# Softmax max-subtraction rows: one row per head, with the selector pattern built on the device through a DRAM scratch tensor

A Trainium2 kernel in raw Bass, reviewed for correctness before it was run.

## The reference

~~~python
import numpy as np
import jax
import jax.numpy as jnp
def _softmax(x, axis=-1):
    return jax.nn.softmax(x, axis=axis)
def _gelu(x):
    return jax.nn.gelu(x, approximate=True)
def _silu(x):
    return jax.nn.silu(x)
def _sigmoid(x):
    return jax.nn.sigmoid(x)
def _layernorm(x, axis=-1, eps=1e-05):
    m = jnp.mean(x, axis=axis, keepdims=True)
    v = jnp.var(x, axis=axis, keepdims=True)
    return (x - m) / jnp.sqrt(v + eps)
def _scatter_add(tgt, idx, src, axis=0):
    return tgt.at[idx].add(src)
def _segment_sum(src, seg, n):
    return jax.ops.segment_sum(src, seg, n)
kernel_name = 'mk_flamingo_gated_d1_seqx_r8_5738bb'
def setup_inputs(seed: int=0):
    np.random.seed(seed)
    _w = jnp.asarray
    def _rec_inputs():
        import jax
        import jax.numpy as jnp
        _rk = jax.random.key(seed)
        x = 7.22e-05 + 1 * jax.random.normal(jax.random.fold_in(_rk, 1), (32, 128, 128), jnp.float32)
        _lenS = 128 - jax.random.randint(jax.random.fold_in(_rk, 7), (32,), 0, max(1, 128 // 4) + 1, jnp.int32)
        _lenS2 = 77 - jax.random.randint(jax.random.fold_in(_rk, 8), (32,), 0, max(1, 77 // 4) + 1, jnp.int32)
        _ctx_1024P = jax.random.normal(jax.random.fold_in(_rk, 11), (32, 16, 128), jnp.float32)
        _ctx_1024c = jax.random.dirichlet(jax.random.fold_in(_rk, 511), 0.3 * jnp.ones((16,), jnp.float32), (32, 77))
        _ctx_1024t = jnp.einsum('bsk,bkd->bsd', _ctx_1024c, _ctx_1024P)
        _ctx_1024t = _ctx_1024t * jax.lax.rsqrt(jnp.mean(jnp.square(_ctx_1024t)) + 1e-12) * 0.953939
        ctx_1024 = 4.13588e-05 + 0.999923 * (_ctx_1024t + 0.3 * jax.random.normal(jax.random.fold_in(_rk, 611), (32, 77, 128), jnp.float32))
        _g = jax.random.normal(jax.random.fold_in(_rk, 9001), (2, 1), jnp.float32)
        _g = jnp.sign(_g) * jnp.maximum(jnp.abs(_g), 1.0) + (_g == 0) * 1.0
        g_xattn = _g[0]
        g_ffn = _g[1]
        return (x, ctx_1024, g_xattn, g_ffn)
    x, ctx_1024, g_xattn, g_ffn = _rec_inputs()
    def _L0_xattn_setup():
        import jax, jax.numpy as jnp
        import numpy as np
        D_MODEL = 128
        H = 16
        D_K = D_MODEL // H
        key = jax.random.key(seed)
        ks = jax.random.split(key, 7)
        B, S = (4, 256)
        q = jax.random.normal(ks[0], (B, S, D_MODEL), dtype=jnp.float32)
        k = jax.random.normal(ks[1], (B, S, D_MODEL), dtype=jnp.float32)
        v = jax.random.normal(ks[2], (B, S, D_MODEL), dtype=jnp.float32)
        scale = 1.0 / np.sqrt(D_MODEL)
        w_q = jax.random.normal(ks[3], (D_MODEL, D_MODEL), dtype=jnp.float32) * scale
        w_k = jax.random.normal(ks[4], (D_MODEL, D_MODEL), dtype=jnp.float32) * scale
        w_v = jax.random.normal(ks[5], (D_MODEL, D_MODEL), dtype=jnp.float32) * scale
        w_o = jax.random.normal(ks[6], (D_MODEL, D_MODEL), dtype=jnp.float32) * scale
        return {'q': q, 'k': k, 'v': v, 'w_q': w_q, 'w_k': w_k, 'w_v': w_v, 'w_o': w_o}
    _L0_xattn_all = _L0_xattn_setup()
    _L0_xattn_in = {k: v for k, v in _L0_xattn_all.items() if k in ('w_q', 'w_k', 'w_v', 'w_o')}
    del _L0_xattn_all
    def _L0_ffn_setup():
        import jax, jax.numpy as jnp
        import numpy as np
        D_MODEL = 128
        D_FF = 512
        NUM_M = 2
        E_ROUTER = 8 * NUM_M - 1
        D_FF_R = D_FF // NUM_M
        TOP_K = NUM_M * 2 - 1
        B, T = (2, 256)
        def _expert_stack(x, W1, b1, W2, b2):
            h = jax.nn.gelu(jnp.einsum('btd,edf->ebtf', x, W1) + b1[:, None, None, :], approximate=False)
            return jnp.einsum('ebtf,efd->ebtd', h, W2) + b2[:, None, None, :]
        key = jax.random.key(seed)
        ks = jax.random.split(key, 12)
        s = lambda fan_in: 1.0 / np.sqrt(fan_in)
        x = jax.random.normal(ks[0], (B, T, D_MODEL), dtype=jnp.float32)
        sW1 = jax.random.uniform(ks[1], (1, D_MODEL, D_FF), jnp.float32, -s(D_MODEL), s(D_MODEL))
        sb1 = jax.random.uniform(ks[2], (1, D_FF), jnp.float32, -s(D_MODEL), s(D_MODEL))
        sW2 = jax.random.uniform(ks[3], (1, D_FF, D_MODEL), jnp.float32, -s(D_FF), s(D_FF))
        sb2 = jax.random.uniform(ks[4], (1, D_MODEL), jnp.float32, -s(D_FF), s(D_FF))
        rW1 = jax.random.uniform(ks[5], (E_ROUTER, D_MODEL, D_FF_R), jnp.float32, -s(D_MODEL), s(D_MODEL))
        rb1 = jax.random.uniform(ks[6], (E_ROUTER, D_FF_R), jnp.float32, -s(D_MODEL), s(D_MODEL))
        rW2 = jax.random.uniform(ks[7], (E_ROUTER, D_FF_R, D_MODEL), jnp.float32, -s(D_FF_R), s(D_FF_R))
        rb2 = jax.random.uniform(ks[8], (E_ROUTER, D_MODEL), jnp.float32, -s(D_FF_R), s(D_FF_R))
        gW = jax.random.uniform(ks[9], (D_MODEL, E_ROUTER), jnp.float32, -s(D_MODEL), s(D_MODEL))
        gb = jax.random.uniform(ks[10], (E_ROUTER,), jnp.float32, -s(D_MODEL), s(D_MODEL))
        return {'x': x, 'sW1': sW1, 'sb1': sb1, 'sW2': sW2, 'sb2': sb2, 'rW1': rW1, 'rb1': rb1, 'rW2': rW2, 'rb2': rb2, 'gW': gW, 'gb': gb}
    _L0_ffn_all = _L0_ffn_setup()
    _L0_ffn_in = {k: v for k, v in _L0_ffn_all.items() if k in ('sW1', 'sb1', 'sW2', 'sb2', 'rW1', 'rb1', 'rW2', 'rb2', 'gW', 'gb')}
    del _L0_ffn_all
    return {'x': x, 'ctx_1024': ctx_1024, 'g_xattn': g_xattn, 'g_ffn': g_ffn, 'L0_xattn_w_q': _L0_xattn_in['w_q'], 'L0_xattn_w_k': _L0_xattn_in['w_k'], 'L0_xattn_w_v': _L0_xattn_in['w_v'], 'L0_xattn_w_o': _L0_xattn_in['w_o'], 'L0_ffn_sW1': _L0_ffn_in['sW1'], 'L0_ffn_sb1': _L0_ffn_in['sb1'], 'L0_ffn_sW2': _L0_ffn_in['sW2'], 'L0_ffn_sb2': _L0_ffn_in['sb2'], 'L0_ffn_rW1': _L0_ffn_in['rW1'], 'L0_ffn_rb1': _L0_ffn_in['rb1'], 'L0_ffn_rW2': _L0_ffn_in['rW2'], 'L0_ffn_rb2': _L0_ffn_in['rb2'], 'L0_ffn_gW': _L0_ffn_in['gW'], 'L0_ffn_gb': _L0_ffn_in['gb']}
def reference(x, ctx_1024, g_xattn, g_ffn, L0_xattn_w_q, L0_xattn_w_k, L0_xattn_w_v, L0_xattn_w_o, L0_ffn_sW1, L0_ffn_sb1, L0_ffn_sW2, L0_ffn_sb2, L0_ffn_rW1, L0_ffn_rb1, L0_ffn_rW2, L0_ffn_rb2, L0_ffn_gW, L0_ffn_gb):
    import jax
    import jax.numpy as jnp
    def _L0_xattn_ref(q, k, v, w_q, w_k, w_v, w_o):
        import jax, jax.numpy as jnp
        import numpy as np
        D_MODEL = 128
        H = 16
        D_K = D_MODEL // H
        B, S, _ = q.shape
        def proj(x, w):
            y = jnp.einsum('bsd,ed->bse', x, w)
            return y.reshape(B, -1, H, D_K).transpose(0, 2, 1, 3)
        query = proj(q, w_q)
        key_ = proj(k, w_k)
        value = proj(v, w_v)
        scores = jnp.einsum('bhqd,bhkd->bhqk', query, key_) / jnp.sqrt(jnp.float32(D_K))
        attn = jax.nn.softmax(scores, axis=-1)
        x = jnp.einsum('bhqk,bhkd->bhqd', attn, value)
        x = x.transpose(0, 2, 1, 3).reshape(B, S, H * D_K)
        return jnp.einsum('bsd,ed->bse', x, w_o)
    def _L0_ffn_ref(x, sW1, sb1, sW2, sb2, rW1, rb1, rW2, rb2, gW, gb):
        import jax, jax.numpy as jnp
        import numpy as np
        D_MODEL = 128
        D_FF = 512
        NUM_M = 2
        E_ROUTER = 8 * NUM_M - 1
        D_FF_R = D_FF // NUM_M
        TOP_K = NUM_M * 2 - 1
        B, T = (2, 256)
        def _expert_stack(x, W1, b1, W2, b2):
            h = jax.nn.gelu(jnp.einsum('btd,edf->ebtf', x, W1) + b1[:, None, None, :], approximate=False)
            return jnp.einsum('ebtf,efd->ebtd', h, W2) + b2[:, None, None, :]
        shared_enc = _expert_stack(x, sW1, sb1, sW2, sb2).sum(0)
        weights = jax.nn.softmax(x @ gW + gb, axis=-1)
        topv, topi = jax.lax.top_k(weights, TOP_K)
        gated = (jax.nn.one_hot(topi, E_ROUTER, dtype=weights.dtype) * topv[..., None]).sum(axis=-2)
        router_out = _expert_stack(x, rW1, rb1, rW2, rb2)
        router_enc = jnp.einsum('ebtd,bte->btd', router_out, gated)
        return shared_enc + router_enc + x
    x = x + jnp.tanh(g_xattn[0]) * _L0_xattn_ref(_layernorm(x, axis=-1), ctx_1024, ctx_1024, L0_xattn_w_q, L0_xattn_w_k, L0_xattn_w_v, L0_xattn_w_o)
    x = x + jnp.tanh(g_ffn[0]) * _L0_ffn_ref(_layernorm(x, axis=-1), L0_ffn_sW1, L0_ffn_sb1, L0_ffn_sW2, L0_ffn_sb2, L0_ffn_rW1, L0_ffn_rb1, L0_ffn_rW2, L0_ffn_rb2, L0_ffn_gW, L0_ffn_gb)
    return x
_drawn_inputs = setup_inputs
def setup_inputs(seed=0):
    import zlib
    import numpy as np
    out = dict(_drawn_inputs(seed))
    spreads = {}
    factors = {'L0_ffn_rb1': 3.745}
    for name, (base, spread) in spreads.items():
        noise = np.random.default_rng([zlib.crc32(name.encode()), seed]).standard_normal(out[name].shape)
        drawn = base * np.exp(spread * noise) if base else spread * noise
        out[name] = jnp.asarray(drawn.astype(out[name].dtype))
    for name, factor in factors.items():
        out[name] = (out[name] * factor).astype(out[name].dtype)
    return out
~~~

## The kernel before

This version passed the check below.

Parts that the change does not touch are left out, as marked.

~~~python
import math
from contextlib import ExitStack
import concourse.bass as bass
from concourse import mybir
P = 128
F32 = mybir.dt.float32
F32R = mybir.dt.float32r
I32 = mybir.dt.int32
U32 = mybir.dt.uint32
ALU = mybir.AluOpType
ACT = mybir.ActivationFunctionType
AX = mybir.AxisListType
EPS = 1e-5
def flamingo_kernel(nc, x, ctxT, g_xattn, g_ffn, wqT, wkT, wvT, woT, w1_chunks, b1_cols, sW2, packs, b2, sb2,
                    gW, gb, ident, picks, consts, out):
    B, S, D = x.shape
    KP = ctxT.shape[1] // B
    KV = KP - 1
    H, DK = 16, 8
    HQ = 4
    HG = H // HQ
    GR = HQ * DK
    KS = 3 * GR
    KT = KS + HQ
    QIN, KIN = 4 * 16, 3 * HQ * 16
    GB = 4
    NG = B // GB
    GT = GB * S
    GK = GB * KP
    EP = gW.shape[1]
    E = EP - 1
    NCH = w1_chunks.shape[1]
    CR, CS = 2, 4
    K = 3
    SCALE = float(DK) ** -0.5
    HALF = NG // 2
    BT = HALF * GT
    BLK = 256
    BC = BLK // P
    NB = BT * K // BLK + E - 1
    NU = 2 * NB
    NW = -(-NB // 3)
    NX = NY = 4
    AREA = 4096
    SPARE = (E - 1) * AREA + BT + 2 * BLK
    HALF_ROWS = (E + 1) * AREA
    WPK = packs.shape[2]
    VP = 64
    ROUTE = 13
    PIECES = -(-NCH // 4)
    TABLE_AT = HALF * GB + 9
    xd = nc.dram_tensor("rows_by_expert", [2 * HALF_ROWS, D], F32)
    qd = nc.dram_tensor("q_split", [2, P, 2, GT], F32)
    kd = nc.dram_tensor("k_split", [2, P, 2, GK], F32)
    yd = [nc.dram_tensor(f"outs_by_block{h}", [NB * BLK, D], F32) for h in range(2)]
    with ExitStack() as ctx:
        def sb(name, shape, dt=F32):
            return ctx.enter_context(nc.sbuf_tensor(name, shape, dt))
        def sem(name):
            return ctx.enter_context(nc.semaphore(name))
        x_all = sb("x_all", [P, B, D])
        xn2_all = sb("xn2_all", [P, B, D])
        ctx_buf = sb("ctx_buf", [P, 2, GK])
        w_qT, w_kT, w_vT, w_oT = (sb(n, [P, P]) for n in ("w_qT", "w_kT", "w_vT", "w_oT"))
        w1 = sb("w1", [P, 2, NCH, P], F32R)
# ... lines 66 to 85 left out
        ident_sb = sb("ident_sb", [P, P])
        ident_r = sb("ident_r", [P, P], F32R)
        half_pow = sb("half_pow", [P, GB])
        euler = sb("euler", [P, 1])
        gelu_probe = sb("gelu_probe", [P, 2])
        gates = sb("gates", [P, 2])
        tanh_g = sb("tanh_g", [P, 2])
        zeros = sb("zeros", [P, 4 * D])
        stats1 = sb("stats1", [P, GB, 6])
        stats2 = sb("stats2", [P, 2 * GB, 6])
        mv1, mv2 = (sb(n, [P, GB, 2]) for n in ("mv1", "mv2"))
        var1, rstd1, shift1, var2, rstd2, shift2 = (sb(n, [P, GB]) for n in ("var1", "rstd1", "shift1", "var2", "rstd2", "shift2"))
        zero_rows = sb("zero_rows", [P, P], F32R)
        xn = sb("xn", [P, GB, D])
        xnT = sb("xnT", [P, GT])
        q_parts = sb("q_parts", [P, 2, GT], F32R)
        k_parts = sb("k_parts", [P, 2, GK], F32R)
        q_stack = sb("q_stack", [P, 2, HG, GT], F32R)
        k_heads = sb("k_heads", [P, 2, HG, HQ, GB, KP], F32R)
        w1_ring = sb("w1_ring", [P, NX, 2, CR, P], F32R)
        max_cols = sb("max_cols", [P, 2, H], F32R)
        v_pad = sb("v_pad", [P, 2, GB * H // 2 * VP])
        probs = sb("probs", [P, 2, H * S])
        oT = sb("oT", [P, 2, 2 * S])
        r_den = sb("r_den", [P, H // 2, 2])
# ... lines 111 to 130 left out
        block_at = sb("block_at", [P, 3 * NW])
        block_code = sb("block_code", [1, 3 * NW])
        block_pair = sb("block_pair", [1, NW])
        block_words = sb("block_words", [1, 2 * NW], I32)
        block_expert = sb("block_expert", [1, 2 * 3 * NW], I32)
        pad_row = sb("pad_row", [1, 2 * E], I32)
        moved = sb("moved", [P, 2, E])
        where = sb("where", [P, GB * HALF // 2, K, E])
        move = sb("move", [P, GB * HALF // 2, K])
        back_row = sb("back_row", [P, NG, GB * K], I32)
        k_flat = k_heads[:].rearrange("p u g h b k -> p (u g h b k)")
        s_hi, s_lo = ([k_flat[:, 2 * m * GT + r * GT:2 * m * GT + (r + 1) * GT] for r in range(2)] for m in range(2))
        picks_raw = xn2_all[KS:KT, 0:10, :].rearrange("p t d -> p (t d)")[:, 0:HQ * GK]
        picks_r = w1_ring[KS:KT].rearrange("p r m c f -> p (r m c f)")[:, 0:HQ * GK]
        w1_now = [w1_ring[:, r] for r in range(NX)]
        q_flat = q_parts[:].rearrange("p m t -> p (m t)")
        xs_hi, xs_lo = ([q_flat[:, (2 * m + r) * BLK:(2 * m + r + 1) * BLK] for r in range(2)] for m in range(2))
        raw_flat = w_raw[:].rearrange("p r c f -> p (r c f)")
        x_rows = [raw_flat[:, r * BLK:(r + 1) * BLK].rearrange("p (c d) -> p c d", c=BC) for r in range(NX)]
        pack_now = [xn[:].rearrange("p b d -> p (b d)")[:, 0:WPK], xnT[:, 0:WPK], k_parts[:].bitcast(F32).rearrange("p m k -> p (m k)")[:, 0:WPK],
                    ctx_buf[:].rearrange("p u k -> p (u k)")[:, 0:WPK]]
        p_flat = probs[:].rearrange("p r t -> p (r t)")
        b2_all = p_flat[:, 0:E * D]
        y_flat = p_flat[:, H * S:2 * H * S]
        y_rows = [y_flat[:, r * BLK:(r + 1) * BLK].rearrange("p (c d) -> p c d", c=BC) for r in range(NY)]
        hid = [y_flat[:, (NY + r * CR) * BLK:(NY + (r + 1) * CR) * BLK].rearrange("p (c t) -> p c t", c=CR) for r in range(2)]
        hid_s = [p_flat[:, r * CS * GT:(r + 1) * CS * GT].rearrange("p (c t) -> p c t", c=CS) for r in range(2)]
        v_flat = v_pad[:].rearrange("p u c -> p (u c)")
        GBACK = GB * K * D
        back_k = k_flat[:, 4 * GT:4 * GT + 5 * GBACK].bitcast(F32)
        back_q = q_stack[:].bitcast(F32).rearrange("p u g t -> p (u g t)")
        back = [b.rearrange("p (m d) -> p m d", m=GB * K) for b in [v_flat[:, r * GBACK:(r + 1) * GBACK] for r in range(2)]
                + [back_k[:, r * GBACK:(r + 1) * GBACK] for r in range(5)] + [back_q[:, 0:GBACK]]]
        mixed = v_flat[:, 2 * GBACK:2 * GBACK + GT].rearrange("p (b d) -> p b d", b=GB)
        psum = ctx.enter_context(nc.psum_tensor("psum", [P, 8, 512], F32))
        s_ps = [psum[:, 0, :], psum[:, 1, :]]
        st_ps = [psum[:, 2, :], psum[:, 3, :]]
        m_ps = psum[0:HQ, 4, :]
        a_ps = psum[:, 6, :]
        t_ps = psum[:, 7, 0:2 * S]
        onT_ps = psum[:, 7, 2 * S:3 * S]
        y_ps = psum[:, 7, 3 * S:4 * S]
        t_heads = t_ps.rearrange("q (s c) -> q s c", c=32)
        w_in = sem("w_in")
        k_weight_in = sem("k_weight_in")
        gate_in = sem("gate_in")
        b2_in = sem("b2_in")
        moe_in = sem("moe_in")
        x_in = [sem(f"x{g}_in") for g in range(NG)]
        ctx_in = [sem(f"ctx{u}_in") for u in range(2)]
# ... lines 181 to 188 left out
        last_in = [sem(f"last{b}_in") for b in range(GB)]
        pads_in = [sem(f"pads{h}_in") for h in range(2)]
        spare_in = sem("spare_in")
        q0_in = [sem(f"q0_{b}_in") for b in range(GB)]
        q00_in = [sem(f"q00_{hg}_in") for hg in range(HG)]
        q_zeroed = sem("q_zeroed")
        k0_rest_in = sem("k0_rest_in")
        q_sent = sem("q_sent")
        k_sent = sem("k_sent")
        pads_ready = sem("pads_ready")
        zeroed = sem("zeroed")
        v_zeroed = sem("v_zeroed")
        picks_raw_in = sem("picks_raw_in")
        picks_round = sem("picks_round")
        picks_in = [sem(f"picks{u}_in") for u in range(2)]
        k_zeroed = sem("k_zeroed")
        probs_zeroed = [sem(f"probs{u}_zeroed") for u in range(2)]
        id_ready = sem("id_ready")
        tanh_done = sem("tanh_done")
        small_split = sem("small_split")
        sb2_scaled = sem("sb2_scaled")
        ln1_step = sem("ln1_step")
        ln1_rstd = sem("ln1_rstd")
        shift1_ready = sem("shift1_ready")
        xn_ready = sem("xn_ready")
        xT_done = sem("xT_done")
# ... lines 215 to 285 left out
        MOE_IN = 6 * 16
# ... lines 287 to 298 left out
        def _(sp):
            def load_x(g):
                sp.dma_start(x_all[:, g * GB:(g + 1) * GB, :], x[g * GB:(g + 1) * GB, :, :].rearrange("b t d -> t b d")).then_inc(x_in[g], 16)
            def load_ctx(g):
                if g >= 2:
                    sp.wait_ge(v_done, g - 1)
                sp.dma_start(ctx_buf[:, g % 2, :], ctxT[:, g * GK:(g + 1) * GK]).then_inc(ctx_in[g % 2], 16)
            def send_k(g):
                sp.wait_ge(k_lo_ready, g + 1)
                if g >= 2:
                    sp.wait_ge(k_in[g % 2], k_loaded(g - 2))
                if g == 2:
                    sp.wait_ge(k0_rest_in, HQ * 16)
                sp.dma_start(kd[g % 2], k_parts[:].bitcast(F32)).then_inc(k_sent, 16)
            def load_k(g, first, end):
# ... lines 314 to 316 left out
                for n in range(first, end):
                    r, hh = divmod(n, HQ)
                    sp.dma_start(k_heads[r * GR + hh * DK:r * GR + (hh + 1) * DK, g % 2, :, hh].bitcast(F32).rearrange("p g b k -> p g (b k)"),
                                 kd[g % 2].rearrange("(g h p) m c -> m h p g c", g=HG, h=HQ)[r // 2, hh]).then_inc(k_in[g % 2], 16)
            def send_q(g):
                sp.wait_ge(q_lo_ready, g + 1)
                if g == 2:
                    for b in range(1, GB):
                        sp.wait_ge(q0_in[b], 3 * 16)
                elif g >= 3:
                    sp.wait_ge(q_in[g % 2], q_loaded(g - 2))
                sp.dma_start(qd[g % 2], q_parts[:].bitcast(F32)).then_inc(q_sent, 16)
            def zero_q(g, done):
                sp.dma_start(q_stack[KS:KT, g % 2].bitcast(F32).rearrange("p g (b s) -> p (g b) s", b=GB), zero_rows[KS:KT, :].bitcast(F32).unsqueeze(1).broadcast_to([HQ, HG * GB, S])
                             ).then_inc(done, 16)
            def direct_q(hg):
                for r, m in enumerate((0, 1, 0)):
                    sp.dma_start(q_stack[r * GR:(r + 1) * GR, 0, hg, 0:S].bitcast(F32), q_parts[hg * GR:(hg + 1) * GR, m, 0:S].bitcast(F32)).then_inc(q00_in[hg], 16)
            def first_q(b):
                sp.wait_ge(q_sent, 16)
                for r, m in enumerate((0, 1, 0)):
                    sp.dma_start(q_stack[r * GR:(r + 1) * GR, 0, :, b * S:(b + 1) * S].bitcast(F32), qd[0].rearrange("(g p) m t -> m p g t", g=HG)[m, :, :, b * S:(b + 1) * S]
                                 ).then_inc(q0_in[b], 16)
            def load_q(g):
                if g >= 2:
                    sp.wait_ge(st_done, (g - 1) * GB * HG)
                if g >= 2:
# ... lines 344 to 351 left out
            def pad_rows(h, e):
                row = sp.value_load(pad_row[0:1, h * E + e:h * E + e + 1], min_val=0, max_val=2 * HALF_ROWS - BLK)
                sp.dma_start(xd[bass.ds(row, BLK), :].rearrange("(p c) d -> p (c d)", c=BC), zeros[:, 0:BC * D]).then_inc(pads_in[h], 16)
            codes = {}
            def load_rows(u):
# ... lines 357 to 372 left out
                             ).then_inc(rows_in[u % NX], 16)
            def load_pack(u):
                if u == 0:
                    sp.wait_ge(xT_done, NG)
                    sp.wait_ge(q_done, NG)
                    sp.wait_ge(v_done, NG)
                    sp.wait_ge(k_sent, NG * 16)
                if u >= NX:
                    sp.wait_ge(l2_done, u - NX + 1)
                sp.dma_start(pack_now[u % NX], packs[bass.ds(codes[u] // (AREA // BLK), 1), :, :].rearrange("e p f -> p (e f)")).then_inc(pack_in[u % NX], 16)
            load_x(0)
            load_ctx(0)
            sp.dma_start(picks_raw, picks).then_inc(picks_raw_in, 16)
            for dst, src in ((w_kT, wkT), (ident_sb, ident)):
                sp.dma_start(dst[:], src).then_inc(k_weight_in, 16)
            load_x(1)
            sp.dma_start(w_qT[:], wqT).then_inc(w_in, 16)
            load_ctx(1)
            for dst, src in ((w_vT, wvT), (w_oT, woT)):
                sp.dma_start(dst[:], src).then_inc(w_in, 16)
            sp.dma_start(gates[:, 0:1], g_xattn.rearrange("(a b) -> a b", a=1).partition_broadcast(P)).then_inc(gate_in, 16)
            sp.dma_start(gates[:, 1:2], g_ffn.rearrange("(a b) -> a b", a=1).partition_broadcast(P)).then_inc(gate_in, 16)
            def load_picks(u):
                sp.wait_ge(picks_round, 1)
                sp.dma_start(k_heads[KS:KT, u].bitcast(F32).rearrange("p g h b k -> p g (h b k)"), picks_r.bitcast(F32).unsqueeze(1).broadcast_to([HQ, HG, HQ * GK])
                             ).then_inc(picks_in[u], 16)
            send_k(0)
            sp.wait_ge(k_zeroed, 1)
            load_picks(0)
            load_k(0, 0, 6)
            sp.wait_ge(q_lo_ready, 1)
            for hg in range(2, HG):
                direct_q(hg)
            send_k(1)
            load_x(2)
            first_q(1)
            sp.wait_ge(k_zeroed, 2)
            load_picks(1)
            first_q(2)
# ... lines 412 to 469 left out
            for b in range(GB):
                sp.wait_ge(combined, (NG - 1) * K + (b + 1) * K)
                sp.dma_start(out[B - GB + b, :, :], x_all[:, B - GB + b, :]).then_inc(out_done, 16)
            sp.wait_ge(out_done, (NG - 1 + GB) * 16)
        @block.gpsimd
        def _(pool):
            pool.memset(half_pow[:], -0.5)
            pool.memset(euler[:], math.e)
            pool.memset(zeros[:], 0.0).then_inc(zeroed, 1)
            pool.memset(chosen[:].bitcast(F32), 0.0)
            pool.memset(seen[:].bitcast(F32), 0.0)
            pool.memset(ones_r[:].bitcast(F32), 1.0).then_inc(zeroed, 1)
            pool.wait_ge(zeroed, 2)
            nc.gpsimd.tensor_copy(zero_rows[:], zeros[:, 0:P]).then_inc(zeroed, 1)
            def pow1(g):
                pool.wait_ge(ln1_step, 3 * g + 3)
                if g >= 1:
                    pool.wait_ge(xn_ready, g * GB)
                nc.gpsimd.tensor_tensor(rstd1[:], var1[:], half_pow[:], ALU.pow).then_inc(ln1_rstd, 1)
            def pow2(r):
                pool.wait_ge(ln2_step, 2 * r + 2)
                if r >= 1:
                    pool.wait_ge(xn2_ready, r * GB)
                nc.gpsimd.tensor_tensor(rstd2[:], var2[:], half_pow[:], ALU.pow).then_inc(ln2_rstd, 1)
            def scatter(r, first, end):
                half = r // HALF
                if first == 0:
                    pool.wait_ge(rows_placed, r + 1)
                for m in range(first, end):
                    nc.gpsimd.indirect_dma_start(xd[:, :], bass.IndirectOffsetOnAxis(ap=row_of[:, r, m:m + 1], axis=0),
                                                 xn2_all[:, r * GB + m // K, :], None).then_inc(scattered[half], 16)
            def trail_w1(p):
                chunks = slice(p * 4, min(p * 4 + 4, NCH))
# ... lines 503 to 505 left out
                if p + 2 < PIECES:
                    ends = min(p * 4 + 12, NCH)
                    pool.wait_ge(w1_ready, p + 1)
                    nc.gpsimd.dma_start(w_raw[:, p % 2, 0:ends - p * 4 - 8, :], w1_chunks[:, p * 4 + 8:ends, :]).then_inc(w_raw_next[p % 2], 16)
            pool.memset(k_heads[:, 0, 0:2].bitcast(F32), 0.0)
            pow1(0)
            pool.memset(k_heads[:, 0, 2:HG].bitcast(F32), 0.0).then_inc(k_zeroed, 1)
            pool.wait_ge(k_zeroed, 1)
            pool.memset(q_stack[KS:P].bitcast(F32), 0.0).then_inc(q_zeroed, 1)
            pool.wait_ge(q_zeroed, 1)
            pow1(1)
            pool.wait_ge(k_sent, 16)
            for hh in range(HQ):
                pool.dma_start(k_heads[2 * GR + hh * DK:2 * GR + (hh + 1) * DK, 0, :, hh].bitcast(F32).rearrange("p g b k -> p g (b k)"),
                               kd[0].rearrange("(g h p) m c -> m h p g c", g=HG, h=HQ)[1, hh]).then_inc(k0_rest_in, 16)
            pool.wait_ge(ln1_rstd, 2)
            pool.memset(k_heads[:, 1].bitcast(F32), 0.0).then_inc(k_zeroed, 1)
            pool.wait_ge(k_zeroed, 2)
            pool.memset(probs[P // 2:P, 1], 0.0).then_inc(probs_zeroed[1], 1)
# ... lines 525 to 547 left out
            def gather(n):
# ... lines 549 to 561 left out
                nc.gpsimd.indirect_dma_start(back[j][:, k * GB + b, :], None, yd[half][:, :],
                                             bass.IndirectOffsetOnAxis(ap=back_row[:, j, b * K + k:b * K + k + 1], axis=0)).then_inc(back_in[j] if j < NG - 1 else last_in[b], 16)
            def pow_logits(r, first, end):
                pool.wait_ge(route_step, r * ROUTE + 4)
# ... lines 566 to 590 left out
        def _(act):
            def lead_k(g):
                act.wait_ge(k_done, g + 1)
                if g >= 1:
                    act.wait_ge(k_sent, g * 16)
                nc.scalar.activation(k_parts[:, 0, :], front_bank(g, 0)[:, 0:GK], ACT.Copy).then_inc(k_hi_ready, 1)
            def xT_leaves(g):
                act.wait_ge(xT_done, g + 1)
                nc.scalar.activation(xnT[:], front_bank(g, 1), ACT.Copy).then_inc(xT_out, 1)
            def lead_q(g):
                act.wait_ge(q_done, g + 1)
                if g >= 1:
                    act.wait_ge(q_sent, g * 16)
                if g == 1:
                    for hg in range(HG):
                        act.wait_ge(q00_in[hg], 3 * 16)
                nc.scalar.activation(q_parts[:, 0, :], front_bank(g, 2), ACT.Copy).then_inc(q_hi_ready, 1)
            def apply1(g, first, end):
                act.wait_ge(shift1_ready, g + 1)
# ... lines 610 to 616 left out
                for b in range(first, end):
                    ins = nc.scalar.activation(xn2_all[:, r * GB + b, :], x_all[:, r * GB + b, :], ACT.Identity, bias=shift2[:, b:b + 1], scale=rstd2[:, b:b + 1])
                ins.then_inc(xn2_ready, end - first)
            def lead_x2(r):
                act.wait_ge(x2T_done, r + 1)
                nc.scalar.activation(x2_hi[:], psum[:, 5, :], ACT.Copy).then_inc(x2_hi_ready, 1)
            def exp_logits(r):
                act.wait_ge(route_step, r * ROUTE + 4)
                nc.scalar.activation(expd[:], shifted[:], ACT.Exp).then_inc(soft_exp, 1)
            def max_rows(n):
                act.wait_ge(mT_done, n + 1)
                b, u = n % GB, n // GB % 2
                nc.scalar.activation(q_stack[KS:KT, u, :, b * S:(b + 1) * S], m_ps.rearrange("h (g s) -> h g s", g=HG), ACT.Copy).then_inc(m_ready, 1)
            def exps(n, hg):
                act.wait_ge(st_done, n * HG + hg + 1)
                if n < 2 and hg == 0:
                    act.wait_ge(probs_zeroed[n], 1)
                if hg == 0 and n >= 2:
                    act.wait_ge(av_done, n - 1)
                nc.scalar.activation(probs[0:KV, n % 2, hg * 512:(hg + 1) * 512], st_ps[hg % 2][0:KV, :], ACT.Exp, scale=SCALE).then_inc(exp_done, 1)
            def oT_leaves(n):
                act.wait_ge(av_done, n + 1)
                if n >= 2:
                    act.wait_ge(t1_done, n - 1)
                nc.scalar.activation(oT[:, n % 2, :], a_ps[:, 0:2 * S], ACT.Copy).then_inc(oT_ready, 1)
            def onT_leaves(n):
                act.wait_ge(t2_done, n + 1)
                if n >= 2:
                    act.wait_ge(wo_done, n - 1)
                nc.scalar.activation(onT[:, n % 2, :], onT_ps, ACT.Copy).then_inc(onT_ready, 1)
            def lead_w1(p):
                chunks = slice(p * 4, min(p * 4 + 4, NCH))
                act.wait_ge(w_raw_in[p % 2] if p < 2 else w_raw_next[p % 2], max(p // 2, 1) * 16)
                nc.scalar.activation(w1[:, 0, chunks, :], w_raw[:, p % 2, 0:chunks.stop - p * 4, :], ACT.Copy).then_inc(w1_lead, 1)
            act.wait_ge(picks_raw_in, 16)
            nc.scalar.activation(picks_r, picks_raw, ACT.Copy).then_inc(picks_round, 1)
            apply1(0, 0, GB)
            lead_k(0)
            xT_leaves(0)
            act.wait_ge(k_sent, 16)
            act.wait_ge(k_zeroed, 1)
            for hh in range(2, HQ):
                act.dma_start(k_heads[GR + hh * DK:GR + (hh + 1) * DK, 0, :, hh].bitcast(F32).rearrange("p g b k -> p g (b k)"),
                              kd[0].rearrange("(g h p) m c -> m h p g c", g=HG, h=HQ)[0, hh]).then_inc(k_in[0], 16)
            lead_q(0)
            lead_k(1)
            act.wait_ge(q_lo_ready, 1)
            for hg in range(2):
                for r, m in enumerate((0, 1, 0)):
                    act.dma_start(q_stack[r * GR:(r + 1) * GR, 0, hg, 0:S].bitcast(F32), q_parts[hg * GR:(hg + 1) * GR, m, 0:S].bitcast(F32)).then_inc(q00_in[hg], 16)
            act.dma_start(qd[0], q_parts[:].bitcast(F32)).then_inc(q_sent, 16)
            apply1(1, 0, GB)
            nc.scalar.activation(ident_r[:], ident_sb[:], ACT.Copy).then_inc(id_ready, 1)
            xT_leaves(1)
            act.wait_ge(gate_in, 32)
# ... lines 672 to 709 left out
            def lead_rows(u):
                act.wait_ge(turned, u + 1)
                if u >= 2:
                    act.wait_ge(l1_done, (u - 1) * CR)
                nc.scalar.activation(xs_hi[u % 2], psum[:, u % 2, 0:BLK], ACT.Copy).then_inc(xs_hi_ready, 1)
            def gelu(u):
                if u >= 2:
# ... lines 717 to 722 left out
            def pad_rows(h, e):
                row = act.value_load(pad_row[0:1, h * E + e:h * E + e + 1], min_val=0, max_val=2 * HALF_ROWS - BLK)
                act.dma_start(xd[bass.ds(row, BLK), :].rearrange("(p c) d -> p (c d)", c=BC), zeros[:, 0:BC * D]).then_inc(pads_in[h], 16)
            lead_rows(0)
            lead_rows(1)
# ... lines 728 to 745 left out
            def lead_shared(j):
                act.wait_ge(s_turned, j + 1)
                if j >= 2:
                    act.wait_ge(s_l1, (j - 1) * CS)
                nc.scalar.activation(s_hi[j % 2], psum[:, j % 2, :], ACT.Copy).then_inc(s_hi_ready, 1)
            def gelu_shared(j):
                if j >= 2:
# ... lines 753 to 759 left out
                for c in range(CS):
                    act.wait_ge(s_l1, j * CS + c + 1)
                    nc.scalar.activation(hid_s[j % 2][:, c, :], psum[:, (2, 3, 5, 7)[c], :], ACT.Gelu, bias=b1c[:, c:c + 1]).then_inc(s_gelu, 1)
            lead_shared(0)
            lead_shared(1)
# ... lines 765 to 769 left out
        def _(dve):
# ... lines 771 to 777 left out
            def var1_of(g):
# ... lines 779 to 782 left out
                dve.wait_ge(ln1_step, 3 * g + 2)
                nc.vector.tensor_scalar(var1[:], mv1[:, :, 1:2].rearrange("p b a -> p (b a)"), EPS, None, ALU.add).then_inc(ln1_step, 1)
            def shift1_of(g):
                dve.wait_ge(ln1_rstd, g + 1)
# ... lines 787 to 789 left out
            def trail_k(g):
                dve.wait_ge(k_hi_ready, g + 1)
                nc.vector.tensor_tensor(k_parts[:, 1, :], front_bank(g, 0)[:, 0:GK], k_parts[:, 0, :].bitcast(F32), ALU.subtract).then_inc(k_lo_ready, 1)
            def trail_q(g):
                dve.wait_ge(q_hi_ready, g + 1)
# ... lines 795 to 801 left out
            def maxima(n, hg):
                if hg == 0 and n >= 2:
                    dve.wait_ge(mT_done, n - 1)
                dve.wait_ge(s_done, n * HG + hg + 1)
                nc.vector.tensor_reduce(max_cols[:, n % 2, hg * HQ:(hg + 1) * HQ],
# ... lines 807 to 1117 left out
            def trail_shared(j):
                dve.wait_ge(s_hi_ready, j + 1)
                nc.vector.tensor_tensor(s_lo[j % 2], psum[:, j % 2, :], s_hi[j % 2].bitcast(F32), ALU.subtract).then_inc(s_lo_ready, 1)
            def add_shared(j):
                dve.wait_ge(s_l2, j + 1)
                if j >= 1:
                    dve.wait_ge(s_added, j)
                group = slice(j * GB, (j + 1) * GB)
                nc.vector.tensor_tensor(mixed, psum[:, 4 + j % 2 * 2, :].rearrange("p (b d) -> p b d", b=GB), xn2_all[:, group, :], ALU.add).then_inc(s_mixed, 1)
                dve.wait_ge(s_mixed, j + 1)
                if j == 0:
# ... lines 1129 to 1142 left out
        def _(pe):
            def front_k(g):
                pe.wait_ge(ctx_in[g % 2], (g // 2 + 1) * 16)
                if g >= 2:
                    pe.wait_ge(q_lo_ready, g + 1)
                nc.tensor.matmul(front_bank(g, 0)[:, 0:GK], w_kT[:], ctx_buf[:, g % 2, :], start=True, stop=True).then_inc(k_done, 1)
            def front_x(g):
                pe.wait_ge(xn_ready, (g + 1) * GB)
# ... lines 1151 to 1157 left out
            def front_q(g):
                pe.wait_ge(xT_out, g + 1)
                if g == 1:
                    pe.wait_ge(q_lo_ready, 1)
                nc.tensor.matmul(front_bank(g, 2), w_qT[:], xnT[:], start=True, stop=True).then_inc(q_done, 1)
            def front_v(g):
                if g == 1:
# ... lines 1165 to 1173 left out
            def scores(n, hg):
# ... lines 1175 to 1184 left out
                if b == 0 and hg == 0:
                    pe.wait_ge(k_in[g % 2], k_loaded(g))
                    if g == 0:
                        pe.wait_ge(k0_rest_in, HQ * 16)
                if n == 0:
                    pe.wait_ge(q00_in[hg], 3 * 16)
                elif g == 0 and hg == 0:
                    pe.wait_ge(q0_in[b], 3 * 16)
                if n * HG + hg >= 2:
                    pe.wait_ge(max_done, n * HG + hg - 1)
                nc.tensor.matmul(s_ps[hg % 2][:, 0:HQ * KP].rearrange("q (h k) -> q h k", h=HQ), q_stack[:, g % 2, hg, b * S:(b + 1) * S],
                                 k_heads[:, g % 2, hg, :, b], start=True, stop=True).then_inc(s_done, 1)
            def turn_max(n):
                pe.wait_ge(max_done, n * HG + HG)
                if n == 0:
                    pe.wait_ge(v_out, 1)
                else:
                    pe.wait_ge(m_ready, n)
                for hg in range(HG):
                    ins = nc.tensor.matmul(m_ps[:, hg * S:(hg + 1) * S], max_cols[:, n % 2, hg * HQ:(hg + 1) * HQ], ident_r[:], start=True, stop=True)
                ins.then_inc(mT_done, 1)
            def scores_t(n, hg):
                b, g = n % GB, n // GB
                if hg == 0:
                    pe.wait_ge(m_ready, n + 1)
                if n * HG + hg >= 2:
                    pe.wait_ge(exp_done, n * HG + hg - 1)
                for hh in range(HQ):
                    ins = nc.tensor.matmul(st_ps[hg % 2][0:KV, hh * S:(hh + 1) * S], k_heads[:, g % 2, hg, hh, b, 0:KV],
                                           q_stack[:, g % 2, hg, b * S:(b + 1) * S], start=True, stop=True)
                ins.then_inc(st_done, 1)
            def values(n):
                b, g = n % GB, n // GB
# ... lines 1218 to 1243 left out
            def project(n):
                pe.wait_ge(onT_ready, n + 1)
                nc.tensor.matmul(y_ps, onT[:, n % 2, :], w_oT[:], start=True, stop=True).then_inc(wo_done, 1)
            def turn_x2(r):
                pe.wait_ge(xn2_ready, (r + 1) * GB)
# ... lines 1249 to 1281 left out
            def table(h, step):
                ps = table_ps
                if step == 0:
                    pe.wait_ge(route_step, (HALF * (h + 1) - 1) * ROUTE + 12)
                    nc.tensor.matmul(ps[0:2, 16:16 + EP], ones_r[:, 0:2], seen[:, (h + 1) * HALF, :], start=True, stop=True)
                    nc.tensor.matmul(ps[0:EP, 0:2], seen[:, (h + 1) * HALF, :], ones_r[:, 0:2], start=True, stop=True).then_inc(counted, 1)
                elif step == 1:
                    pe.wait_ge(counts_out, h + 1)
                    nc.tensor.matmul(ps[:, 2:4], expert_rows, counts[:], start=True, stop=True).then_inc(expanded, 1)
                elif step == 2:
                    pe.wait_ge(filled_out, h + 1)
                    nc.tensor.matmul(ps[:, 4:6], after, filled[:], start=True, stop=True).then_inc(slotted, 1)
                else:
                    pe.wait_ge(at_ready, h + 1)
                    nc.tensor.matmul(ps[0:1, 32:32 + 3 * NW], row_vals, block_at[:], start=True, stop=True)
                    nc.tensor.matmul(ps[0:1, 72:72 + 3 * NW], expert_vals, block_at[:], start=True, stop=True)
                    nc.tensor.matmul(ps[:, 112:112 + E], filled[:, 0:1].broadcast_to([P, P]), before, start=True, stop=True).then_inc(table_done, 1)
            pe.wait_ge(k_weight_in, 2 * 16)
            front_k(0)
# ... lines 1301 to 1318 left out
            def layer1(u):
                pe.wait_ge(xs_lo_ready, u + 1)
                pe.wait_ge(staged, u + 1)
                for c in range(CR):
# ... lines 1323 to 1326 left out
                    nc.tensor.matmul(ps, w1_now[u % NX][:, 0, c, :], xs_lo[u % 2], start=False, stop=False)
                    nc.tensor.matmul(ps, w1_now[u % NX][:, 1, c, :], xs_hi[u % 2], start=False, stop=True).then_inc(l1_done, 1)
            def layer2(u):
                pe.wait_ge(gelu_done, (u + 1) * CR)
# ... lines 1331 to 1337 left out
            for t in range(B):
# ... lines 1339 to 1380 left out
                if o == 2 and g >= 2:
                    if g == 2:
                        pe.wait_ge(zeroed, 2)
                    ranks(g - 2)
                if o == 3 and g >= 1:
# ... lines 1386 to 1425 left out
            def layer1_shared(j):
                pe.wait_ge(s_lo_ready, j + 1)
                for c in range(CS):
# ... lines 1429 to 1434 left out
                    nc.tensor.matmul(ps, w1[:, 0, c, :], s_lo[j % 2], start=False, stop=False)
                    nc.tensor.matmul(ps, w1[:, 1, c, :], s_hi[j % 2], start=False, stop=True).then_inc(s_l1, 1)
            def layer2_shared(j):
                pe.wait_ge(s_gelu, (j + 1) * CS)
# ... lines 1439 to 1445 left out
                                               w2_shared[:, c, :], start=c == 0, stop=c == CS - 1)
                ins.then_inc(s_l2, 1)
            turn_shared(0)
            turn_shared(1)
            layer1_shared(0)
            for j in range(NG):
                if j + 2 < NG:
                    turn_shared(j + 2)
                if j + 1 < NG:
                    layer1_shared(j + 1)
                layer2_shared(j)
_INS = ["x", "ctxT", "g_xattn", "g_ffn", "wqT", "wkT", "wvT", "woT", "w1_chunks", "b1_cols", "sW2", "packs", "b2", "sb2",
        "gW", "gb", "ident", "picks", "consts"]
def kernel(**inputs):
    import numpy as np
    import concourse.bacc as bacc
    from concourse.bass_utils import run_bass_kernel_spmd
    data = {k.replace("L0_xattn_", "").replace("L0_ffn_", ""): np.asarray(v) for k, v in inputs.items()}
    ctx = data.pop("ctx_1024")
    ctx = np.concatenate([ctx, ctx[:, -1:]], axis=1)
    data["ctxT"] = ctx.transpose(2, 0, 1).reshape(ctx.shape[2], -1)
    for n in "qkvo":
        data[f"w{n}T"] = data.pop(f"w_{n}").T
    d = data["sW1"].shape[1]
    experts = data["gW"].shape[1]
    data["w1_chunks"] = np.concatenate([w.reshape(len(w), d, -1, P).transpose(1, 0, 2, 3).reshape(d, -1, P) for w in (data["sW1"], data["rW1"])], axis=1)
    data["sW2"] = data["sW2"].reshape(-1, d)
    data["b1_cols"] = np.concatenate([b.reshape(-1, P) for b in (data["sb1"], data["rb1"])]).T
    w2 = data["rW2"].reshape(experts, 2, P, d).transpose(0, 2, 1, 3).reshape(experts, P, 2 * d)
    data["b2"] = data["rb2"].reshape(-1)
    b1 = data["rb1"].reshape(experts, 2, P).transpose(0, 2, 1)
    data["packs"] = np.concatenate([w2, b1], axis=2)
    data["packs"] = np.concatenate([data["packs"], np.zeros_like(data["packs"][:1])])
    data["ident"] = np.eye(P, dtype=np.float32)
    rows = np.arange(P)
    heads = np.arange(4)[None]
    data["picks"] = np.repeat(-1.0 * (rows[:4, None] == heads), 4 * ctx.shape[1], axis=1).astype(np.float32)
    data["gW"] = np.concatenate([data["gW"], np.zeros((d, 1), np.float32)], axis=1)
    half = data["x"].shape[0] * data["x"].shape[1] // 2
    size = 256
    per = half // size
    blocks = -(-(half * 3 // size + experts - 1) // 3) * 3
    real = rows < experts * per
    after = rows[:, None] < rows[None]
    expert_rows = (rows[:, None] == rows[None] // per) & real[None] & (rows[:, None] < experts)
    iota = np.broadcast_to(np.arange(experts), (P, experts))
    before = rows[:, None] // per < np.arange(experts)[None]
    floor = np.where(real, rows % per * size, 1 << 24)
    area = 4096
# ... lines 1495 to 1500 left out
    for name in _INS:
        a = np.ascontiguousarray(data[name])
        arrays[f"in_{name}"] = a
        args.append(nc.dram_tensor(f"in_{name}", a.shape, mybir.dt.from_np(a.dtype), kind="ExternalInput").ap())
    shape = data["x"].shape
    args.append(nc.dram_tensor("out_0", shape, F32, kind="ExternalOutput").ap())
# ... lines 1507 to 1510 left out
~~~

## The change

The change gives each of the 16 heads its own row in the stacked contraction, so one matmul transposes all the row maxima and one activation copies them into every head group of `q_stack`. The matching -1 selector in `k_heads` is no longer an input. A DRAM scratch `pd` is zero-filled, its diagonal blocks are overwritten with -1 from a small memset tile, and the result is loaded into both `k_heads` buffers. This removes three small matmuls per sequence, the `picks` input and the ACT rounding copy at the start of the kernel.

~~~diff
--- before.py
+++ after.py
@@ -11,18 +11,18 @@
 ACT = mybir.ActivationFunctionType
 AX = mybir.AxisListType
 EPS = 1e-5
 def flamingo_kernel(nc, x, ctxT, g_xattn, g_ffn, wqT, wkT, wvT, woT, w1_chunks, b1_cols, sW2, packs, b2, sb2,
-                    gW, gb, ident, picks, consts, out):
+                    gW, gb, ident, consts, out):
     B, S, D = x.shape
     KP = ctxT.shape[1] // B
     KV = KP - 1
     H, DK = 16, 8
     HQ = 4
     HG = H // HQ
     GR = HQ * DK
     KS = 3 * GR
-    KT = KS + HQ
+    KT = KS + H
     QIN, KIN = 4 * 16, 3 * HQ * 16
     GB = 4
     NG = B // GB
     GT = GB * S
@@ -49,8 +49,9 @@
     ROUTE = 13
     PIECES = -(-NCH // 4)
     TABLE_AT = HALF * GB + 9
     xd = nc.dram_tensor("rows_by_expert", [2 * HALF_ROWS, D], F32)
+    pd = nc.dram_tensor("max_picks", [H * (H + 1) * GK], F32)
     qd = nc.dram_tensor("q_split", [2, P, 2, GT], F32)
     kd = nc.dram_tensor("k_split", [2, P, 2, GK], F32)
     yd = [nc.dram_tensor(f"outs_by_block{h}", [NB * BLK, D], F32) for h in range(2)]
     with ExitStack() as ctx:
@@ -94,9 +95,9 @@
         stats1 = sb("stats1", [P, GB, 6])
         stats2 = sb("stats2", [P, 2 * GB, 6])
         mv1, mv2 = (sb(n, [P, GB, 2]) for n in ("mv1", "mv2"))
         var1, rstd1, shift1, var2, rstd2, shift2 = (sb(n, [P, GB]) for n in ("var1", "rstd1", "shift1", "var2", "rstd2", "shift2"))
-        zero_rows = sb("zero_rows", [P, P], F32R)
+        zero_rows = sb("zero_rows", [P, GT], F32R)
         xn = sb("xn", [P, GB, D])
         xnT = sb("xnT", [P, GT])
         q_parts = sb("q_parts", [P, 2, GT], F32R)
         k_parts = sb("k_parts", [P, 2, GK], F32R)
@@ -139,10 +140,9 @@
         move = sb("move", [P, GB * HALF // 2, K])
         back_row = sb("back_row", [P, NG, GB * K], I32)
         k_flat = k_heads[:].rearrange("p u g h b k -> p (u g h b k)")
         s_hi, s_lo = ([k_flat[:, 2 * m * GT + r * GT:2 * m * GT + (r + 1) * GT] for r in range(2)] for m in range(2))
-        picks_raw = xn2_all[KS:KT, 0:10, :].rearrange("p t d -> p (t d)")[:, 0:HQ * GK]
-        picks_r = w1_ring[KS:KT].rearrange("p r m c f -> p (r m c f)")[:, 0:HQ * GK]
+        minus = w1_ring[0:H].rearrange("p r m c f -> p (r m c f)")[:, 0:GK]
         w1_now = [w1_ring[:, r] for r in range(NX)]
         q_flat = q_parts[:].rearrange("p m t -> p (m t)")
         xs_hi, xs_lo = ([q_flat[:, (2 * m + r) * BLK:(2 * m + r + 1) * BLK] for r in range(2)] for m in range(2))
         raw_flat = w_raw[:].rearrange("p r c f -> p (r c f)")
@@ -164,9 +164,9 @@
         mixed = v_flat[:, 2 * GBACK:2 * GBACK + GT].rearrange("p (b d) -> p b d", b=GB)
         psum = ctx.enter_context(nc.psum_tensor("psum", [P, 8, 512], F32))
         s_ps = [psum[:, 0, :], psum[:, 1, :]]
         st_ps = [psum[:, 2, :], psum[:, 3, :]]
-        m_ps = psum[0:HQ, 4, :]
+        m_ps = psum[0:H, 4, 0:S]
         a_ps = psum[:, 6, :]
         t_ps = psum[:, 7, 0:2 * S]
         onT_ps = psum[:, 7, 2 * S:3 * S]
         y_ps = psum[:, 7, 3 * S:4 * S]
@@ -197,10 +197,10 @@
         k_sent = sem("k_sent")
         pads_ready = sem("pads_ready")
         zeroed = sem("zeroed")
         v_zeroed = sem("v_zeroed")
-        picks_raw_in = sem("picks_raw_in")
-        picks_round = sem("picks_round")
+        picks_zeroed = sem("picks_zeroed")
+        picks_laid = sem("picks_laid")
         picks_in = [sem(f"picks{u}_in") for u in range(2)]
         k_zeroed = sem("k_zeroed")
         probs_zeroed = [sem(f"probs{u}_zeroed") for u in range(2)]
         id_ready = sem("id_ready")
@@ -326,10 +326,9 @@
                 elif g >= 3:
                     sp.wait_ge(q_in[g % 2], q_loaded(g - 2))
                 sp.dma_start(qd[g % 2], q_parts[:].bitcast(F32)).then_inc(q_sent, 16)
             def zero_q(g, done):
-                sp.dma_start(q_stack[KS:KT, g % 2].bitcast(F32).rearrange("p g (b s) -> p (g b) s", b=GB), zero_rows[KS:KT, :].bitcast(F32).unsqueeze(1).broadcast_to([HQ, HG * GB, S])
-                             ).then_inc(done, 16)
+                sp.dma_start(q_stack[KS:KT, g % 2].bitcast(F32), zero_rows[KS:KT, :].bitcast(F32).unsqueeze(1).broadcast_to([H, HG, GT])).then_inc(done, 16)
             def direct_q(hg):
                 for r, m in enumerate((0, 1, 0)):
                     sp.dma_start(q_stack[r * GR:(r + 1) * GR, 0, hg, 0:S].bitcast(F32), q_parts[hg * GR:(hg + 1) * GR, m, 0:S].bitcast(F32)).then_inc(q00_in[hg], 16)
             def first_q(b):
@@ -381,22 +380,26 @@
                     sp.wait_ge(l2_done, u - NX + 1)
                 sp.dma_start(pack_now[u % NX], packs[bass.ds(codes[u] // (AREA // BLK), 1), :, :].rearrange("e p f -> p (e f)")).then_inc(pack_in[u % NX], 16)
             load_x(0)
             load_ctx(0)
-            sp.dma_start(picks_raw, picks).then_inc(picks_raw_in, 16)
             for dst, src in ((w_kT, wkT), (ident_sb, ident)):
                 sp.dma_start(dst[:], src).then_inc(k_weight_in, 16)
+            sp.wait_ge(zeroed, 3)
+            sp.dma_start(pd[0:H * H * GK].rearrange("(p c k) -> p c k", p=P, k=GK), zero_rows[:, 0:GK].bitcast(F32).unsqueeze(1).broadcast_to([P, H * H // P, GK])
+                         ).then_inc(picks_zeroed, 16)
             load_x(1)
             sp.dma_start(w_qT[:], wqT).then_inc(w_in, 16)
             load_ctx(1)
             for dst, src in ((w_vT, wvT), (w_oT, woT)):
                 sp.dma_start(dst[:], src).then_inc(w_in, 16)
             sp.dma_start(gates[:, 0:1], g_xattn.rearrange("(a b) -> a b", a=1).partition_broadcast(P)).then_inc(gate_in, 16)
             sp.dma_start(gates[:, 1:2], g_ffn.rearrange("(a b) -> a b", a=1).partition_broadcast(P)).then_inc(gate_in, 16)
             def load_picks(u):
-                sp.wait_ge(picks_round, 1)
-                sp.dma_start(k_heads[KS:KT, u].bitcast(F32).rearrange("p g h b k -> p g (h b k)"), picks_r.bitcast(F32).unsqueeze(1).broadcast_to([HQ, HG, HQ * GK])
+                sp.wait_ge(picks_laid, 16)
+                sp.dma_start(k_heads[KS:KT, u].bitcast(F32).rearrange("p g h b k -> p (g h b k)"), pd[0:H * H * GK].rearrange("(h c) -> h c", h=H)
                              ).then_inc(picks_in[u], 16)
+            sp.wait_ge(picks_zeroed, 16)
+            sp.dma_start(pd[:].rearrange("(h c) -> h c", h=H)[:, 0:GK], minus.bitcast(F32)).then_inc(picks_laid, 16)
             send_k(0)
             sp.wait_ge(k_zeroed, 1)
             load_picks(0)
             load_k(0, 0, 6)
@@ -478,10 +481,11 @@
             pool.memset(zeros[:], 0.0).then_inc(zeroed, 1)
             pool.memset(chosen[:].bitcast(F32), 0.0)
             pool.memset(seen[:].bitcast(F32), 0.0)
             pool.memset(ones_r[:].bitcast(F32), 1.0).then_inc(zeroed, 1)
-            pool.wait_ge(zeroed, 2)
-            nc.gpsimd.tensor_copy(zero_rows[:], zeros[:, 0:P]).then_inc(zeroed, 1)
+            pool.memset(minus.bitcast(F32), -1.0)
+            pool.memset(zero_rows[:].bitcast(F32), 0.0).then_inc(zeroed, 1)
+            pool.wait_ge(zeroed, 3)
             def pow1(g):
                 pool.wait_ge(ln1_step, 3 * g + 3)
                 if g >= 1:
                     pool.wait_ge(xn_ready, g * GB)
@@ -625,9 +629,9 @@
                 nc.scalar.activation(expd[:], shifted[:], ACT.Exp).then_inc(soft_exp, 1)
             def max_rows(n):
                 act.wait_ge(mT_done, n + 1)
                 b, u = n % GB, n // GB % 2
-                nc.scalar.activation(q_stack[KS:KT, u, :, b * S:(b + 1) * S], m_ps.rearrange("h (g s) -> h g s", g=HG), ACT.Copy).then_inc(m_ready, 1)
+                nc.scalar.activation(q_stack[KS:KT, u, :, b * S:(b + 1) * S], m_ps.unsqueeze(1).broadcast_to([H, HG, S]), ACT.Copy).then_inc(m_ready, 1)
             def exps(n, hg):
                 act.wait_ge(st_done, n * HG + hg + 1)
                 if n < 2 and hg == 0:
                     act.wait_ge(probs_zeroed[n], 1)
@@ -647,10 +651,8 @@
             def lead_w1(p):
                 chunks = slice(p * 4, min(p * 4 + 4, NCH))
                 act.wait_ge(w_raw_in[p % 2] if p < 2 else w_raw_next[p % 2], max(p // 2, 1) * 16)
                 nc.scalar.activation(w1[:, 0, chunks, :], w_raw[:, p % 2, 0:chunks.stop - p * 4, :], ACT.Copy).then_inc(w1_lead, 1)
-            act.wait_ge(picks_raw_in, 16)
-            nc.scalar.activation(picks_r, picks_raw, ACT.Copy).then_inc(picks_round, 1)
             apply1(0, 0, GB)
             lead_k(0)
             xT_leaves(0)
             act.wait_ge(k_sent, 16)
@@ -1199,11 +1201,9 @@
                 if n == 0:
                     pe.wait_ge(v_out, 1)
                 else:
                     pe.wait_ge(m_ready, n)
-                for hg in range(HG):
-                    ins = nc.tensor.matmul(m_ps[:, hg * S:(hg + 1) * S], max_cols[:, n % 2, hg * HQ:(hg + 1) * HQ], ident_r[:], start=True, stop=True)
-                ins.then_inc(mT_done, 1)
+                nc.tensor.matmul(m_ps, max_cols[:, n % 2, :], ident_r[:], start=True, stop=True).then_inc(mT_done, 1)
             def scores_t(n, hg):
                 b, g = n % GB, n // GB
                 if hg == 0:
                     pe.wait_ge(m_ready, n + 1)
@@ -1454,9 +1454,9 @@
                 if j + 1 < NG:
                     layer1_shared(j + 1)
                 layer2_shared(j)
 _INS = ["x", "ctxT", "g_xattn", "g_ffn", "wqT", "wkT", "wvT", "woT", "w1_chunks", "b1_cols", "sW2", "packs", "b2", "sb2",
-        "gW", "gb", "ident", "picks", "consts"]
+        "gW", "gb", "ident", "consts"]
 def kernel(**inputs):
     import numpy as np
     import concourse.bacc as bacc
     from concourse.bass_utils import run_bass_kernel_spmd
@@ -1477,10 +1477,8 @@
     data["packs"] = np.concatenate([w2, b1], axis=2)
     data["packs"] = np.concatenate([data["packs"], np.zeros_like(data["packs"][:1])])
     data["ident"] = np.eye(P, dtype=np.float32)
     rows = np.arange(P)
-    heads = np.arange(4)[None]
-    data["picks"] = np.repeat(-1.0 * (rows[:4, None] == heads), 4 * ctx.shape[1], axis=1).astype(np.float32)
     data["gW"] = np.concatenate([data["gW"], np.zeros((d, 1), np.float32)], axis=1)
     half = data["x"].shape[0] * data["x"].shape[1] // 2
     size = 256
     per = half // size
~~~

## The check

The check is the build for the chip, then a run in the instruction-level simulator with its race detector on. The run must end, and the outputs must be finite and agree with the reference within bounds. The ways it can end:

A. it passes
B. a data race: two accesses to the same memory (SBUF, PSUM or DRAM) that nothing orders, a PSUM bank conflict among them
C. a semaphore race: a wait that different increments can meet, or an increment or clear that is not ordered with a wait and can change what the wait sees
D. deadlock or hang: instructions wait on each other for ever, whether the build finds the cycle, the simulator stops, or the run times out
E. NaN or inf turns up in an output or on the way
F. wrong values: finite, but they differ from the reference by more than the check allows
G. a read of memory that was never written or still holds another tile's data, or an access out of bounds
H. the build refuses the kernel: no space, an operand or instruction that the hardware rules do not allow, or a check of the builder such as low-precision accumulation
I. the chip stops the program with an error

## The review, before the run

**Selector layout (highest risk).** `GK` = 4·78 = 312.
- `load_picks` reads `pd[0:H * H * GK]` as 16 rows of 4992. The destination flattens `g h b k`, so head `g*4+hh` starts at column `(g*4+hh)*312`.
- The diagonal block of row h therefore starts at `h*4992 + h*312 = h*17*312`. The -1 write views all of `pd` as `(h c)` with c = 17·312 and takes `[:, 0:GK]`, which is the same offset.
- The last block ends at 15·5304 + 312 = 79872 = `H*H*GK`, inside the zeroed and loaded range. The unwritten tail of 4992 elements is never read.
- The zero fill `(p c k)` with p = 128, k = 312 gives c = 2, matching `[P, H * H // P, GK]`.

**Order through `pd`.**
- The zero DMA increments `picks_zeroed`, and SP waits for 16 before the -1 DMA.
- That DMA increments `picks_laid`, and `load_picks` waits for 16. WAW and RAW are both closed, and each semaphore has exactly one DMA.

**Sources.**
- `minus` and `zero_rows` are written by Pool memsets. The third `zeroed` increment sits on the later memset, and `sp.wait_ge(zeroed, 3)` precedes the zero fill of `pd` and the -1 write, which read them.
- An unsignalled memset followed by a signalled one on Pool is already used for `seen`, which PE reads after `zeroed` reaches 2.
- The `zeroed` total is still 3. Pool's own wait moves from 2 to 3 and still covers `half_pow` before `pow1`.
- `minus` borrows `w1_ring` partitions 0–15. The -1 DMA has finished before `load_picks`, so the expert staging much later is behind the `picks_in` chain.

**`k_heads` rows 96–111.** Pool zeroes each buffer, and `load_picks(u)` follows `k_zeroed` u+1. Key loads touch only rows 0–95. Rows 112–127 stay zero.

**`q_stack` rows 96–111.**
- The initial memset covers `KS:P`. `zero_q` now clears 16 rows as `[16, 4, 512]` from a `zero_rows` widened to 512, still one DMA, so `QIN` = 64 holds.
- `scores(n)` sees zeros there. `max_rows(n)` writes only after `mT_done`, which follows all four `s_done` of that n.
- In `scores_t`, only row h = `hg*4+hh` has a -1, so exactly that head's maximum is subtracted. The other rows contribute 0 times a finite number.

**Transposed maxima in PSUM.**
- `max_cols[:, n % 2, :]` is [128, 16], so `m_ps` is [16, 128]: partitions 0–15 of bank 4, still quadrant 0.
- `turn_max` waits for `max_done` at 4n+4 and for `m_ready` n, so the next write follows ACT's read. `mT_done` still rises once per n.
- The single matmul has `start=True`, so no stale accumulation is possible.
- The activation reads a zero-step middle dimension [16, 4, 128] into 16 partitions starting at 96, which is a legal shape.

**float32r.** `k_heads` and `ones_r` were already memset through an F32 view, and `kd` already fed `k_heads` from F32 DRAM. The values -1 and 0 are exact. No new kind of producer appears.

**Deadlock.** The opening Pool memsets depend on nothing, and SP's new waits depend only on them and on its own DMAs. ACT loses a wait. No cycle forms.

**Least trusted: SBUF space.**
- `zero_rows` grows by 1536 bytes per partition. The old picks were aliases, so nothing is freed.
- The large visible tensors total about 190,000 bytes before the change, taking `w_raw` as 4 KiB. The Trainium skill's SBUF page gives about 208 KiB (212,992 bytes) usable, leaving roughly 23 KB for the tensors not shown.
- Plausible sizes for those (`x2_hi`, a low part, `onT`, `w2_shared`, constants, routing tables) come to about 18 KB. The growth probably fits, but the margin is thin.
- A hidden use of `zero_rows[:]` that relies on its old width is a smaller doubt.

Chances: A 0.84, B 0.04, C 0.01, D 0.02, E 0.01, F 0.02, G 0.01, H 0.05, I 0.00.

Forecast: A

## The result

The version passed the check. It also gave the right result on a Trainium2 chip.

## An earlier try

An earlier version of this change failed with a data race:

~~~text
RaceCondition: Single-core race (core 0)
READ(half_pow) without proper synchronization with prior op WRITE(half_pow) which is Pool instruction #5, but this READ is only synchronized with Pool instructions through #4.
Prior Instruction I-2569 :  PL Memset out=[dt.float32@half_pow_set:[[4, 128], [1, 4]]] mode=Const constant=3204448256 
Current Instruction I-2579 :  PL TensorTensor wait:S[ln1_step]>=3 out=[dt.float32@rstd1_set:[[4, 128], [1, 4]]] in=[dt.float32@var1_set:[[4, 128], [1, 4]], dt.float32@half_pow_set:[[4, 128], [1, 4]]] op=AluOpType.pow  update:S[ln1_rstd]++1
~~~

From that version to this one:

~~~diff
--- before.py
+++ after.py
@@ -478,18 +478,19 @@
         def _(pool):
             pool.memset(half_pow[:], -0.5)
             pool.memset(euler[:], math.e)
             pool.memset(zeros[:], 0.0).then_inc(zeroed, 1)
             pool.memset(chosen[:].bitcast(F32), 0.0)
             pool.memset(seen[:].bitcast(F32), 0.0)
             pool.memset(ones_r[:].bitcast(F32), 1.0).then_inc(zeroed, 1)
             pool.memset(minus.bitcast(F32), -1.0)
             pool.memset(zero_rows[:].bitcast(F32), 0.0).then_inc(zeroed, 1)
+            pool.wait_ge(zeroed, 3)
             def pow1(g):
                 pool.wait_ge(ln1_step, 3 * g + 3)
                 if g >= 1:
                     pool.wait_ge(xn_ready, g * GB)
                 nc.gpsimd.tensor_tensor(rstd1[:], var1[:], half_pow[:], ALU.pow).then_inc(ln1_rstd, 1)
             def pow2(r):
                 pool.wait_ge(ln2_step, 2 * r + 2)
                 if r >= 1:
                     pool.wait_ge(xn2_ready, r * GB)
~~~

## Why

**The Pool wait decides it, and the earlier try shows why.** The old prologue had `pool.wait_ge(zeroed, 2)` in front of the `tensor_copy` into `zero_rows`. It did a second job: it was also the only printed wait that ordered `pool.memset(half_pow[:], -0.5)` before `pow1`, which reads `half_pow` on the same engine. The earlier try had the new memsets and no Pool wait in the prologue. The detector reported `READ(half_pow) without proper synchronization with prior op WRITE(half_pow)`, with the Pool read waiting only on `S[ln1_step]>=3`.

SP's own `sp.wait_ge(zeroed, 3)` could not stand in for it. `load_x(0)` is issued before that wait, so a statistics chain fed by it carries no news of Pool's memsets. The version under review adds one line, `pool.wait_ge(zeroed, 3)`, after the increment on the `zero_rows` memset. The three increments in the prologue make exactly 3, the last one comes after the `half_pow` memset, and the race is gone.

**The scratch tensor `pd`.** Two DMAs write overlapping bytes and the two `load_picks` DMAs read them.
- The zero fill increments `picks_zeroed`. SP waits for 16 before the -1 write. That increments `picks_laid`, and `load_picks` waits for 16.
- The Trainium skill's DMA page says that DMAs on one queue may finish out of order and that only the full completion count orders them. Without `sp.wait_ge(picks_zeroed, 16)` a zero could land on top of a -1 (not run).

**The diagonal.** With `GK` = 312 the load gives row h a pitch of 16·312 = 4992. The -1 write uses a pitch of 17·312 = 5304. Block h starts at 5304h = 4992h + 312h, which is head h's slot in row h. The fill covers 128·2·312 = 79872 elements, all that is loaded. A pitch of 4992 in the -1 write would have put every -1 in head 0 (not run).

**The rows of `q_stack`.** `KT` is now 112. `zero_q`, `max_rows` and, on the `k_heads` side, `load_picks` all follow it, and the initial memset (`KS:P`) already covers those rows. `zero_q` is still one DMA with one increment of 16, so `QIN` = 4·16 stands. Had `zero_q` kept four rows, rows 100 to 111 would have carried old maxima into the later `scores` (not run).

**The maxima in PSUM.** `m_ps` is partitions 0–15 of bank 4. The single matmul has `start=True` and increments `mT_done` once per n, as the last of four did before. `pe.wait_ge(m_ready, n)` holds the next write until ACT has read the previous one.

**Space.** `zero_rows` grew from 512 to 2048 bytes per partition. The build accepted it.

**What the evidence does not settle.** Correct output is weak evidence for the selector. A shift common to all keys of one query cancels in softmax if the denominator comes from the same `probs`, so a misplaced -1 may show only through underflow or overflow. The arithmetic above carries that point. The waits on `picks_in`, and those that guard the reuse of `w1_ring`, are in lines left out; for them the evidence is the passed check and the chip run, not the printed code.

## On a chip

The version also gave the right result on a Trainium2 chip, so that question is answered for the run reported. That run does not show every relative timing of the engines and DMA queues; for `pd` and `half_pow` it is the waits quoted from the code that order the accesses. Whether the earlier try would have read a stale `half_pow` on a chip is not run.

## The review in hindsight

The forecast was right, and the step that decided it is "Pool's own wait moves from 2 to 3 and still covers `half_pow` before `pow1`". That is exactly the line whose absence made the earlier try fail, and the review tied the wait to a buffer that its new position does not mention. The pitch calculation for the diagonal, 5304 against 4992, was also carried through to the last block.

Three points were thinner. The review leaned on "the `picks_in` chain" for the reuse of `w1_ring`, though no wait on `picks_in` is in the printed lines. It named SBUF space as least trusted, on guessed sizes for tensors not shown; the build took the larger `zero_rows`, and the place an earlier try had really broken was the Pool prologue. It also did not say that softmax hides a wrong common shift, so a passing output does not by itself confirm the selector layout.

## What to carry to other kernels

When an instruction is removed together with the wait in front of it, list every later access on that engine that the wait also covered; the earlier try lost the order between the `half_pow` memset and `pow1` this way. Order on the Pool queue was not enough for the race detector here, nor is it, by the Trainium skill's GPSIMD page, for a Pool instruction that reads partitions another core wrote. When DMAs overwrite parts of a DRAM scratch, give each later step a wait for the full completion count of the step before it.
